# Router matmuls moved to the other PSUM bank for later batches and interleaved with attention matmuls

A Trainium2 kernel in raw Bass, reviewed for correctness before it was run.

## The reference

~~~python
import numpy as np
import jax
import jax.numpy as jnp
def _softmax(x, axis=-1):
    return jax.nn.softmax(x, axis=axis)
def _gelu(x):
    return jax.nn.gelu(x, approximate=True)
def _silu(x):
    return jax.nn.silu(x)
def _sigmoid(x):
    return jax.nn.sigmoid(x)
def _layernorm(x, axis=-1, eps=1e-05):
    m = jnp.mean(x, axis=axis, keepdims=True)
    v = jnp.var(x, axis=axis, keepdims=True)
    return (x - m) / jnp.sqrt(v + eps)
def _scatter_add(tgt, idx, src, axis=0):
    return tgt.at[idx].add(src)
def _segment_sum(src, seg, n):
    return jax.ops.segment_sum(src, seg, n)
kernel_name = 'mk_seq_preln_d1_jaxref_r8_7d34bc'
def setup_inputs(seed: int=0):
    np.random.seed(seed)
    _w = jnp.asarray
    def _L0_attn_setup():
        import jax, jax.numpy as jnp
        import numpy as np
        key = jax.random.key(seed)
        k1, k2, k3 = jax.random.split(key, 3)
        N, S, D = (8, 256, 128)
        x = jax.random.normal(k1, (N, S, D), dtype=jnp.float32)
        std = np.sqrt(2.0 / D).astype(np.float32)
        w_lhs = jax.random.normal(k2, (1, 1, D), dtype=jnp.float32) * std
        w_rhs = jax.random.normal(k3, (1, 1, D), dtype=jnp.float32) * std
        return {'x': x, 'w_lhs': w_lhs, 'w_rhs': w_rhs}
    _L0_attn_in = _L0_attn_setup()
    def _L0_ffn_setup():
        import math
        import jax, jax.numpy as jnp
        import numpy as np
        TOP_K = 2
        _GELU_C = math.sqrt(2.0 / math.pi)
        def gelu_new(x):
            return 0.5 * x * (1.0 + jnp.tanh(_GELU_C * (x + 0.044715 * x * x * x)))
        key = jax.random.key(seed)
        ks = jax.random.split(key, 6)
        B, T, C, E, H = (2, 256, 128, 8, 512)
        s_in = 1.0 / math.sqrt(C)
        s_hid = 1.0 / math.sqrt(H)
        return {'x': jax.random.normal(ks[0], (B, T, C), dtype=jnp.float32), 'router_w': jax.random.normal(ks[1], (E, C), dtype=jnp.float32) * s_in, 'w_fc': jax.random.normal(ks[2], (E, C, H), dtype=jnp.float32) * s_in, 'b_fc': jax.random.normal(ks[3], (E, H), dtype=jnp.float32) * 0.02, 'w_proj': jax.random.normal(ks[4], (E, H, C), dtype=jnp.float32) * s_hid, 'b_proj': jax.random.normal(ks[5], (E, C), dtype=jnp.float32) * 0.02}
    _L0_ffn_in = _L0_ffn_setup()
    _d = {'L0_attn_x': _L0_attn_in['x'], 'L0_attn_w_lhs': _L0_attn_in['w_lhs'], 'L0_attn_w_rhs': _L0_attn_in['w_rhs'], 'L0_ffn_router_w': _L0_ffn_in['router_w'], 'L0_ffn_w_fc': _L0_ffn_in['w_fc'], 'L0_ffn_b_fc': _L0_ffn_in['b_fc'], 'L0_ffn_w_proj': _L0_ffn_in['w_proj'], 'L0_ffn_b_proj': _L0_ffn_in['b_proj']}
    _x0 = _d['L0_attn_x']
    _d['L0_attn_x'] = jax.random.normal(jax.random.fold_in(jax.random.key(seed), 1), (4, 1024, 128), dtype=_x0.dtype)
    del _x0
    return _d
def reference(L0_attn_x, L0_attn_w_lhs, L0_attn_w_rhs, L0_ffn_router_w, L0_ffn_w_fc, L0_ffn_b_fc, L0_ffn_w_proj, L0_ffn_b_proj):
    def _L0_attn_ref(x, w_lhs, w_rhs):
        import jax, jax.numpy as jnp
        import numpy as np
        lhs = x * w_lhs
        rhs = x * w_rhs
        scores = jnp.einsum('nsd,ntd->nst', lhs, rhs)
        attn = jax.nn.softmax(scores, axis=2)
        return jnp.einsum('nst,ntd->nsd', attn, x)
    def _L0_ffn_ref(x, router_w, w_fc, b_fc, w_proj, b_proj):
        import math
        import jax, jax.numpy as jnp
        import numpy as np
        TOP_K = 2
        _GELU_C = math.sqrt(2.0 / math.pi)
        def gelu_new(x):
            return 0.5 * x * (1.0 + jnp.tanh(_GELU_C * (x + 0.044715 * x * x * x)))
        B, T, C = x.shape
        E = router_w.shape[0]
        N = B * T
        xf = x.reshape(N, C)
        logits = xf @ router_w.T
        probs = jax.nn.softmax(logits, axis=-1)
        topk_probs, topk_idx = jax.lax.top_k(probs, TOP_K)
        topk_probs = topk_probs / jnp.sum(topk_probs, axis=-1, keepdims=True)
        combine = jnp.zeros((N, E), dtype=x.dtype).at[jnp.arange(N)[:, None], topk_idx].add(topk_probs)
        h = gelu_new(jnp.einsum('nc,ech->neh', xf, w_fc) + b_fc)
        out = jnp.einsum('neh,ehc->nec', h, w_proj) + b_proj
        y = jnp.einsum('nec,ne->nc', out, combine)
        return y.reshape(B, T, C)
    x = L0_attn_x
    x = x + _L0_attn_ref(_layernorm(x, axis=-1), L0_attn_w_lhs, L0_attn_w_rhs)
    x = x + _L0_ffn_ref(_layernorm(x, axis=-1), L0_ffn_router_w, L0_ffn_w_fc, L0_ffn_b_fc, L0_ffn_w_proj, L0_ffn_b_proj)
    return x
_drawn_inputs = setup_inputs
def setup_inputs(seed=0):
    import zlib
    import numpy as np
    out = dict(_drawn_inputs(seed))
    spreads = {}
    factors = {'L0_ffn_b_fc': 6.116, 'L0_ffn_b_proj': 4.093}
    for name, (base, spread) in spreads.items():
        noise = np.random.default_rng([zlib.crc32(name.encode()), seed]).standard_normal(out[name].shape)
        drawn = base * np.exp(spread * noise) if base else spread * noise
        out[name] = jnp.asarray(drawn.astype(out[name].dtype))
    for name, factor in factors.items():
        out[name] = (out[name] * factor).astype(out[name].dtype)
    return out
~~~

## The kernel before

This version passed the check below.

Parts that the change does not touch are left out, as marked.

~~~python
import math
from contextlib import ExitStack
import concourse.bass as bass
from concourse import mybir
P = 128
F32 = mybir.dt.float32
F32R = mybir.dt.float32r
F16 = mybir.dt.float16
U32 = mybir.dt.uint32
I32 = mybir.dt.int32
ALU = mybir.AluOpType
ACT = mybir.ActivationFunctionType
AX_X = mybir.AxisListType.X
RMAX = bass.bass_isa.ReduceOp.max
EPS = 1e-5
TOP = 2.0 ** 14
def preln_attention_moe(nc, x, w_lhs, w_rhs, router_wT, w_fc, b_fc, w_proj, b_proj, out):
    NT = x.shape[1]
    D = x.shape[2]
    E = router_wT.shape[1]
    HID = w_fc.shape[2]
    HC = HID // P
    B = 4
    BT = NT // B
    S = BT * P
    N = NT * P
    K = 2
    ROW = D + 2
    H = 2
    W = H * P
    NB = 8
    NTILES = -(-((K * N + E * (W - 1)) // W) // NB) * NB
    assert (K * 2 * S - E * (W - 1)) // W >= NB and (K * 3 * S - E * (W - 1)) // W >= 2 * NB
    GROUPS = [slice(0, NB), slice(NB, 2 * NB), slice(2 * NB, NTILES)]
    NH = 4
    NR = 2 * NB
    slots = nc.dram_tensor("slots", [E * N, ROW], F32, kind="Internal").ap()
    SPARE = K * N + E * W
    results = nc.dram_tensor("results", [SPARE + NTILES * W, D], F32, kind="Internal").ap()
    assert D == P and NT % (B * 8) == 0 and E == 8
    with ExitStack() as ctx:
        def sb(name, shape, dt):
            return ctx.enter_context(nc.sbuf_tensor(name, shape, dt))
        def sem(name):
            return ctx.enter_context(nc.semaphore(name))
        TU = BT // 2
        UNITS = 2 * B
        HALF = TU * P
        AUG = D + 1 + E
        RING = 12
        assert HALF == 512 and TU == 4
        res = sb("res", [P, NT, D], F32)
        h_all = sb("h_all", [P, 2 * BT * AUG], F32)
# ... lines 54 to 127 left out
        tiles_i = sb("tiles_i", [P, E], I32)
        tiles = sb("tiles", [P, E], F32)
        ends = [sb(f"ends{i}", [P, E], F32) for i in range(4)]
        last_row = sb("last_row", [P, E], F32)
# ... lines 132 to 160 left out
        bank = [ctx.enter_context(nc.psum_tensor(f"bank{i}", [P, 512], F32)) for i in range(2)]
        sc_ps = ctx.enter_context(nc.psum_tensor("sc_ps", [P, 4, 512], F32))
        av_ps = ctx.enter_context(nc.psum_tensor("av_ps", [P, 2, 512], F32))
        att = av_ps[:, :, :].rearrange("p a (t c) -> p (a t) c", t=2)
        def rank_at(b):
            return bank[1][:, 0:(BT + 1) * E] if b + 1 < B else av_ps[:, 1, 256:256 + (BT + 1) * E]
        x0_in = sem("x0_in")
        x_in = [sem(f"x_in{i}") for i in range(B)]
# ... lines 169 to 189 left out
        rwhi_made = sem("rwhi_made")
        rwlo_made = sem("rwlo_made")
        hrw_made = sem("hrw_made")
        hrw_kept = sem("hrw_kept")
        xlogits_made = sem("xlogits_made")
        scored = sem("scored")
# ... lines 196 to 201 left out
        rows_spread = sem("rows_spread")
        again_shifted = sem("again_shifted")
        shifted = sem("shifted")
        exp_made = sem("exp_made")
        av_done = sem("av_done")
        inv_made = sem("inv_made")
# ... lines 208 to 234 left out
        w_split = sem("w_split")
        empty_made = sem("empty_made")
        emptied = sem("emptied")
        dispatched = [sem(f"dispatched{a}") for a in range(2)]
        table_made = sem("table_made")
        xs_in = [sem(f"xs_in{a}") for a in range(NB)]
        xT_made = sem("xT_made")
        first_turned = sem("first_turned")
        stepped = sem("stepped")
        gelu_done = sem("gelu_done")
        biased_made = sem("biased_made")
        gated_made = sem("gated_made")
        row_made = sem("row_made")
        returned = [sem(f"returned{a}") for a in range(NR)]
        results_in = [sem(f"results_in{b}") for b in range(B)]
        summed = sem("summed")
        added = sem("added")
        stored = sem("stored")
        block = ctx.enter_context(nc.Block())
        N_CONSTS = 22
        FIRST = [(r, c) for r in range(TU) for c in range(2)]
        SECOND = [(4, 0), (5, 0), (4, 1), (6, 0), (5, 1), (7, 0), (6, 1), (7, 1)]
        BLOCKS = FIRST + SECOND
        MAXES = len(FIRST) + len(SECOND)
        EXPS = 2 * BT
        def kept(r):
            return sc_ps[:, r % TU, :]
        def block_bank(n):
            r, c = BLOCKS[n]
            if n < len(FIRST):
                return kept(r) if c == 0 else bank[r % 2][:, :]
            return bank[(r + 1) % 2][:, :] if c == 0 else kept(r)
        def exp_source(n):
            if n < BT:
                return bank[(n // 2 + 1) % 2][:, :] if n % 2 else kept(n // 2)
            return kept(n - BT) if n < BT + TU else again[:, n - BT - TU, :]
        def exp_rows(n):
            if n < BT:
                return (n // 2, TU + n // 2)[n % 2]
            return (n - TU, n - BT - TU)[n >= BT + TU]
        SCORED_WITH = {9: 2, 11: 4, 13: 6}
        SCORED = [n for n in range(MAXES) if n not in SCORED_WITH]
        SHIFTS = BT + TU
        GROUP = 4
        def scored_at(b, n):
            return len(SCORED) * b + SCORED.index(n) + 1
        def shifted_at(b, n):
            return SHIFTS * b + n + 1
        def attended_at(m):
            return m // GROUP + 1
        def maxed_at(b, n):
            return MAXES * b + n + 1
        def exp_at(b, n):
            return EXPS * b + n + 1
        def token_tile(u, t):
            return u * TU + t
        PIECES = BT
        def piece(i):
            return raw_fc[:, i * HID:(i + 1) * HID], wfc_hi[:, i, :], wfc_lo[:, i, :]
        def over(ap, n):
            return ap.unsqueeze(1).to_broadcast([P, n, E])
        def per(ap, n):
            return ap.unsqueeze(2).to_broadcast([P, n, E])
        def make_table(eng, link, settle, group, parts=(0, 1)):
            of = GROUPS[group]
            last_group = group + 1 == len(GROUPS)
            n = of.stop - of.start
            k_, e_, row, last = tile_id[:, of], of_expert[:, of], tile_row[:, of], tile_last[:, of]
            if 0 in parts:
                link(eng.tensor_tensor(count[:, :], next_slot[:, :], region[:, :], ALU.subtract))
                yield
                settle()
                link(eng.tensor_scalar(tiles[:, :], count[:, :], float(W - 1) if last_group else 0.0, None, ALU.add))
                yield
                settle()
                link(eng.tensor_copy(tiles_i[:, :], tiles[:, :]))
                yield
                settle()
                link(eng.tensor_scalar(tiles_i[:, :], tiles_i[:, :], W.bit_length() - 1, None, ALU.logical_shift_right))
                yield
                settle()
                link(eng.tensor_copy(tiles[:, :], tiles_i[:, :]))
                yield
                settle()
                if group == 0:
                    link(eng.tensor_copy(ends[0][:, :], tiles[:, :]))
                    yield
                    settle()
                else:
                    link(eng.tensor_tensor(ends[0][:, :], tiles[:, :], used[:, :], ALU.subtract))
                    yield
                    settle()
# ... lines 327 to 337 left out
                settle()
            if 1 in parts:
                link(eng.tensor_tensor(past[:, of, :], per(k_, n), over(ends[3][:, :], n), ALU.is_ge))
                yield
                settle()
                if group == 0:
                    link(eng.tensor_scalar(offset[:, :], first[:, :], float(-W), None, ALU.mult))
                    yield
                    settle()
                else:
                    link(eng.tensor_tensor(offset[:, :], used[:, :], first[:, :], ALU.subtract))
                    yield
# ... lines 350 to 410 left out
                if not last_group:
# ... lines 412 to 417 left out
                    if group == 0:
                        link(eng.tensor_tensor(used[:, :], taken_now[:, :], offset[:, :], ALU.subtract))
                    else:
                        link(eng.tensor_tensor(taken_now[:, :], taken_now[:, :], offset[:, :], ALU.subtract))
                        yield
# ... lines 423 to 430 left out
        def later(i, least=1):
            return not isinstance(i, int) or i >= least
        def run_tiles(eng, load_experts, step, lag, ahead, between):
            for group in range(2):
# ... lines 435 to 462 left out
        DIGIT = E.bit_length() - 1
        def no_experts(first):
            pass
        def expert_loader(engine, of):
            def load_digits(turn):
                return engine.value_load(turn_experts[0:1, bass.ds(turn, 1)], min_val=0, max_val=E ** NB - 1)
            def load_experts(first):
                if isinstance(first, int) and first == NTILES:
                    of.update({-3: of[NB - 3], -2: of[NB - 2], -1: of[NB - 1]})
                    return
                turn = first // NB
                if isinstance(first, int) and first == 0:
                    digits = {0: load_digits(turn)}
                else:
                    digits = {-1: load_digits(turn - 1), 0: load_digits(turn)}
                for place in range(-3 if -1 in digits else 0, NB):
                    of[place] = (digits[place // NB] >> (DIGIT * (place % NB))) & (E - 1)
            return load_experts
        def up_ps(a, c):
            return sc_ps[:, 2 * (a % 2) + c // 2, (c % 2) * W:(c % 2 + 1) * W]
        def tile_there(k):
            return not isinstance(k, int) or 0 <= k < NTILES
        def up_at(k):
            return k + 1
        def turned_at(k):
            return k - 1 if not isinstance(k, int) else max(k - 1, 1)
        def down_at(k):
            return k + 4
        @block.sync
        def _(sp):
# ... lines 493 to 510 left out
            def load(k, a):
                start = sp.value_load(tile_start[0:1, bass.ds(k, 1)], min_val=0, max_val=E * N - W)
                if later(k, NB):
                    if isinstance(k, int) and k < NB + 3:
                        sp.wait_ge(stepped, turned_at(k - NB))
                    sp.wait_ge(row_made, k - NB + 2)
# ... lines 517 to 529 left out
        def _(pool):
# ... lines 531 to 593 left out
            EMPTY_PIECES = -(-E * H * ROW // HID)
# ... lines 595 to 619 left out
            PACE_OWN = (11, 12, 13, 14, 15)
            PACE_MAX = (0, 2, 4)
            PACE_NEXT = (0, 1, 2, 3, 4, 5, 6, 7)
            SCATTERS = K * BT
            assert len(PACE_OWN) + len(PACE_MAX) + len(PACE_NEXT) == SCATTERS
            def dispatch_own(b, part):
                for i, n in enumerate(PACE_OWN):
                    if (i >= 2) != part:
                        continue
                    pool.wait_ge(exp_made, exp_at(b + 1, n))
                    dispatch(b, i)
            def dispatch_max(b):
# ... lines 632 to 634 left out
            def dispatch_next(b, part):
                for i, n in enumerate(PACE_NEXT):
                    if i // 4 == part:
                        pool.wait_ge(exp_made, exp_at(b + 2, n))
                        dispatch(b, len(PACE_OWN) + len(PACE_MAX) + i)
            for u in range(4):
                scale(u)
            for b in range(B):
# ... lines 643 to 661 left out
                if b >= 1:
                    gate_powers(b - 1)
                if b >= 1 and b + 1 < B:
                    dispatch_own(b - 1, 0)
                if b == B - 1:
# ... lines 667 to 674 left out
                scale_ln2(2 * b)
                if b >= 1 and b + 1 < B:
                    dispatch_own(b - 1, 1)
            for i in range(2, 11):
# ... lines 679 to 685 left out
            LAST_SCATTERS = {3: range(0, 4), 4: range(4, 7), 5: range(7, 10), 6: range(10, 13), 7: range(13, SCATTERS)}
# ... lines 687 to 701 left out
        def _(act):
# ... lines 703 to 709 left out
            def high_parts(u):
                act.wait_ge(h_turned, u + 1)
                b = u // 2
                cols = slice((u % 2) * HALF, (u % 2 + 1) * HALF)
                src = bank[u % 2 if u < 2 else 0][:, :]
                act.activation(hT_hi[:, b % 2, cols], src, ACT.Copy).then_inc(hThi_made, 1)
                act.activation(q_hi[:, b % 2, cols], src, ACT.Copy, scale=w_d[:, 2:3]).then_inc(qhi_made, 1)
            def keep_rows(u):
                act.wait_ge(neg_turned, u + 1)
                act.activation(neg_rows[:, :], bank[0][:, :], ACT.Copy).then_inc(rows_made, 1)
            def keep_again(b, r):
                act.wait_ge(max_made, maxed_at(b, 2 * r + 1))
                act.activation(again[:, r, :], block_bank(2 * r + 1), ACT.Copy).then_inc(again_kept, 1)
            def exponent(b, n):
                m = EXPS * b + n
                if n < SHIFTS:
                    act.wait_ge(shifted, shifted_at(b, n))
                else:
                    act.wait_ge(again_shifted, TU * b + n - SHIFTS + 1)
                if m >= RING:
                    act.wait_ge(av_done, attended_at(m - RING))
                act.activation(probT[:, m % RING, :], exp_source(n), ACT.Exp).then_inc(exp_made, 1)
            def make_h2(u, t):
                act.wait_ge(ln2_shift, u + 1)
# ... lines 734 to 759 left out
            for b in range(B):
# ... lines 761 to 775 left out
                for n in range(BT):
                    exponent(b, n)
                    if n == 0 and b >= 1:
                        make_h2(2 * b - 2, 3)
                    if n in (1, 2, 3, 4) and b + 1 < B:
                        u, t = divmod(2 * (n - 1), TU)
                        normalise(2 * b + 2 + u, t)
                        normalise(2 * b + 2 + u, t + 1)
                    if n in (3, 5) and b == 1:
                        split_weights((n + 3) // 2)
                    if n in (3, 4, 5) and b == 2:
                        split_weights(2 + n)
                    if n >= BT - 2 and b >= 1:
                        for t in (0, 1) if n == BT - 2 else (2, 3):
                            make_h2(2 * b - 1, t)
                keep_rows(2 * b + 1)
                for n in range(BT, EXPS):
                    if n == BT + 2 and b + 1 < B:
                        high_parts(2 * b + 2)
                    if n == BT + 5 and b + 1 < B:
                        high_parts(2 * b + 3)
                    exponent(b, n)
# ... lines 798 to 801 left out
            def copy_xT(k, a):
                if isinstance(k, int) and k < 2:
                    act.wait_ge(first_turned, k + 1)
                else:
                    act.wait_ge(stepped, turned_at(k))
                act.activation(xT[:, a % NH, :], bank[a % 2][:, :].bitcast(F16)[:, 0:2 * W], ACT.Copy).then_inc(xT_made, 1)
            def gelu(k, a):
                e = expert[a]
# ... lines 810 to 816 left out
            def step(k, a):
                if tile_there(k + 2):
                    copy_xT(k + 2, (a + 2) % NB)
                if tile_there(k):
                    gelu(k, a)
                if isinstance(k, int) and k < 2:
                    for t in (0, 1) if k == 0 else (2, 3):
                        make_h2(2 * B - 1, t)
            act.activation(gelu_ready[:, :], scale_down[:, 0:1], ACT.Gelu_apprx_tanh)
            act.wait_ge(table_made, 1)
            copy_xT(0, 0)
            copy_xT(1, 1)
            run_tiles(act, expert_loader(act, expert), step, 0, 1, lambda group: act.wait_ge(table_made, group + 1))
        @block.tensor
        def _(pe):
            pe.wait_ge(consts, N_CONSTS)
            def turn_h(u):
                b = u // 2
                o = bank[u % 2 if u < 2 else 0]
                for t in range(TU):
                    pe.wait_ge(h_made, token_tile(u, t) + 1)
                    mm = pe.transpose(o[:, t * P:(t + 1) * P], h_aug[:, b % 2, (u % 2) * TU + t, 0:D], ident[:, :])
                mm.then_inc(h_turned, 1)
            def parts_made(u):
                pe.wait_ge(hThi_made, u + 1)
                pe.wait_ge(qhi_made, u + 1)
                pe.wait_ge(hTlo_made, u + 1)
                pe.wait_ge(qlo_made, u + 1)
            def score(b, n):
                r, c = BLOCKS[n]
                rows = slice(r * P, (r + 1) * P)
                cols = slice(c * HALF, (c + 1) * HALF)
                a = b % 2
                o = block_bank(n)
                pe.matmul(o, q_hi[:, a, rows], hT_hi[:, a, cols], start=True, stop=False, skip_group_check=True)
                pe.matmul(o, q_hi[:, a, rows], hT_lo[:, a, cols], start=False, stop=False, skip_group_check=True)
                mm = pe.matmul(o, q_lo[:, a, rows], hT_hi[:, a, cols], start=False, stop=True, skip_group_check=True)
                if n in SCORED:
                    mm.then_inc(scored, 1)
            def turn_negs(u):
                pe.wait_ge(negs_made, u + 1)
                for t in range(TU):
                    mm = pe.transpose(bank[0][:, t * P:(t + 1) * P], neg_cols[:, t, :], ident[:, :])
                mm.then_inc(neg_turned, 1)
            def shift_scores(n):
                pe.matmul(exp_source(n), ones_r[:, :], neg_rows[:, :], start=False, stop=True, skip_group_check=True).then_inc(shifted, 1)
            def spread_rows():
                pe.matmul(bank[1][:, :], ones_r[:, :], neg_rows[:, :], start=True, stop=True, skip_group_check=True).then_inc(rows_spread, 1)
            def attend(b, n):
                m = EXPS * b + n
                pe.wait_ge(exp_made, m + 1)
                for t in range(TU):
                    mm = pe.matmul(att[:, t, 0:AUG], probT[:, m % RING, t * P:(t + 1) * P], h_aug[:, b % 2, exp_rows(n), :],
                                   start=(n % BT == 0 and t % 2 == 0), stop=(n % BT == BT - 1), skip_group_check=True)
                if m % GROUP == GROUP - 1:
                    mm.then_inc(av_done, 1)
            def route(b):
                pe.wait_ge(rwlo_made, 1)
                for t in range(BT):
                    rows = slice(t * P, (t + 1) * P)
                    o = bank[0][:, 2 * t * E:2 * (t + 1) * E]
                    pe.matmul(o, hT_hi[:, b % 2, rows], rw_parts[:, :], start=True, stop=False, skip_group_check=True)
                    mm = pe.matmul(o[:, 0:E], hT_lo[:, b % 2, rows], rw_hi, start=False, stop=True, skip_group_check=True)
                mm.then_inc(hrw_made, 1)
            def rank_batch(b):
                rank_ps = rank_at(b)
                pe.wait_ge(taken_made, b + 1)
                pe.matmul(rank_ps[:, :], before[:, :], taken[:, :, :].rearrange("p t e -> p (t e)"), start=True, stop=False,
                          skip_group_check=True)
                for t in range(BT):
                    later_tiles = rank_ps[:, (t + 1) * E:(BT + 1) * E].rearrange("p (t e) -> p t e", e=E)
                    mm = pe.matmul(later_tiles, ones16[:, :], taken[:, t:t + 1, :].to_broadcast([P, BT - t, E]), start=False,
                                   stop=(t == BT - 1), skip_group_check=True)
                mm.then_inc(ranked, 1)
            turn_h(0)
            turn_h(1)
            for b in range(B):
                if b == 0:
                    parts_made(0)
                else:
                    pe.wait_ge(exp_made, exp_at(b - 1, 8))
                score(b, 0)
                if b == 0:
                    parts_made(1)
                else:
                    attend(b - 1, 12)
                    parts_made(2 * b + 1)
                    route(b)
                    attend(b - 1, 13)
                    pe.wait_ge(hrw_kept, b + 1)
                score(b, 1)
                if b >= 1:
                    pe.wait_ge(exp_made, exp_at(b - 1, 9))
                score(b, 2)
                if b >= 1:
                    pe.wait_ge(again_shifted, TU * b)
                score(b, 3)
                if b >= 1:
                    pe.wait_ge(exp_made, exp_at(b - 1, 10))
                score(b, 4)
                if b >= 1:
                    attend(b - 1, 14)
                pe.wait_ge(again_kept, TU * b + 1)
                score(b, 5)
                if b >= 1:
                    pe.wait_ge(exp_made, exp_at(b - 1, 11))
                score(b, 6)
                pe.wait_ge(again_kept, TU * b + 2)
                score(b, 7)
                pe.wait_ge(again_kept, TU * b + 3)
                if b == 0:
                    route(0)
                    pe.wait_ge(hrw_kept, 1)
                else:
                    attend(b - 1, 15)
                turn_negs(2 * b)
                pe.wait_ge(again_kept, TU * b + 4)
                score(b, 8)
                pe.wait_ge(rows_made, 2 * b + 1)
                shift_scores(0)
                pe.wait_ge(max_made, maxed_at(b, 8))
                shift_scores(1)
                score(b, 9)
                shift_scores(2)
                pe.wait_ge(exp_made, exp_at(b, 0))
                score(b, 10)
                if b >= 1:
                    pe.wait_ge(res_made, 2 * b)
                    pe.wait_ge(lgpart_made, 2 * b)
                attend(b, 0)
                pe.wait_ge(max_made, maxed_at(b, 9))
                shift_scores(3)
                attend(b, 1)
                pe.wait_ge(exp_made, exp_at(b, 1))
                score(b, 11)
                shift_scores(4)
                pe.wait_ge(exp_made, exp_at(b, 2))
                score(b, 12)
                attend(b, 2)
                pe.wait_ge(max_made, maxed_at(b, 11))
                shift_scores(5)
                attend(b, 3)
                pe.wait_ge(exp_made, exp_at(b, 3))
                score(b, 13)
                shift_scores(6)
                pe.wait_ge(exp_made, exp_at(b, 4))
                score(b, 14)
                attend(b, 4)
                pe.wait_ge(max_made, maxed_at(b, 13))
                shift_scores(7)
                pe.wait_ge(exp_made, exp_at(b, 6))
                score(b, 15)
                pe.wait_ge(exp_made, exp_at(b, 5))
                if b >= 1:
                    rank_batch(b - 1)
                attend(b, 5)
                attend(b, 6)
                pe.wait_ge(exp_made, exp_at(b, 7))
                turn_negs(2 * b + 1)
                attend(b, 7)
                pe.wait_ge(rows_made, 2 * b + 2)
                shift_scores(8)
# ... lines 979 to 987 left out
                pe.wait_ge(lgpart_made, 2 * b + 1)
                attend(b, 8)
                attend(b, 9)
                attend(b, 10)
                if b + 1 < B:
                    parts_made(2 * b + 2)
                    turn_h(2 * b + 3)
                attend(b, 11)
            for n in range(12, EXPS):
                attend(B - 1, n)
            expert = {}
            def turn_slots(k, a):
                pe.wait_ge(xs_in[a], 16 * (k // NB + 1))
                if later(k, 2):
                    pe.wait_ge(xT_made, k - 1)
                o = bank[a % 2][:, :].bitcast(F16)
                for part in range(2):
                    for h in range(H):
                        x = xs[a][:, h, :].bitcast(F16)[:, part * D:(part + 1) * D]
                        mm = pe.transpose(o[:, part * W + h * P:part * W + (h + 1) * P], x, ident16[:, :])
                if isinstance(k, int) and k < 2:
                    mm.then_inc(first_turned, 1)
            def up(k, a):
                e = expert[a]
# ... lines 1012 to 1014 left out
                for c in range(HC):
# ... lines 1016 to 1018 left out
                    pe.matmul(o, wfc_hi[:, e, w], xT[:, a % NH, W:2 * W], start=False, stop=False, skip_group_check=True)
                    mm = pe.matmul(o, wfc_lo[:, e, w], xT[:, a % NH, 0:W], start=False, stop=True, skip_group_check=True)
                mm.then_inc(stepped, 1)
            def down(k, a, of, last):
                e = of
                pe.wait_ge(gelu_done, k + 1)
                if isinstance(k, int) and k == 1:
                    pe.wait_ge(ranks_kept, B)
                if later(k, 2):
                    pe.wait_ge(biased_made, k - 1)
                for h in range(H):
                    s = slice(h * P, (h + 1) * P)
                    o = av_ps[:, a % 2, h * D:(h + 1) * D]
                    for c in range(HC):
                        mm = pe.matmul(o, hid[:, a % NH, c, s], wpr[:, e, c, :], start=(c == 0 and h == 0), stop=(c == HC - 1), skip_group_check=True)
                if last:
                    mm.then_inc(stepped, 1)
            def step(k, a):
                if tile_there(k + 2):
                    turn_slots(k + 2, (a + 2) % NB)
                if tile_there(k):
                    up(k, a)
                if isinstance(k, int) and k == 2:
                    rank_batch(B - 1)
                if later(k, 2):
                    down(k - 2, (a - 2) % NB, expert[a - 2], not tile_there(k + 1))
            pe.wait_ge(w_split, PIECES)
            pe.wait_ge(wpr_in, 16)
            pe.wait_ge(table_made, 1)
            turn_slots(0, 0)
            turn_slots(1, 1)
            run_tiles(pe, expert_loader(pe, expert), step, 2, 1, lambda group: pe.wait_ge(table_made, group + 1))
        @block.vector
        def _(dve):
            def take_stats(u):
                if u < 2:
                    dve.wait_ge((x0_in, x_in[0])[u], 16)
                else:
                    dve.wait_ge(x_in[u // 2], 16)
                for t in range(TU):
                    ins = dve.bn_stats(stats[:, u % 2, t, :], res[:, token_tile(u, t), :])
                ins.then_inc(stats_made, 1)
                dve.wait_ge(stats_made, u + 1)
                if u >= 2:
                    dve.wait_ge(mean_turned, u - 1)
                for t in range(TU):
                    ins = dve.bn_aggr(moments[:, u % 2, t, :], stats[:, u % 2, t, :])
                ins.then_inc(moments_made, 1)
                dve.wait_ge(moments_made, u + 1)
                if u >= 4:
                    dve.wait_ge(rstd_made, u - 3)
                dve.tensor_scalar(var_eps[:, u % 4, :], moments[:, u % 2, :, 1], EPS, None, ALU.add).then_inc(var_made, 1)
            def take_spread(u):
                dve.wait_ge(var_made, u + 1)
                dve.wait_ge(rstd_made, u + 1)
                at = slice((u % 2) * TU, (u % 2 + 1) * TU)
                dve.tensor_tensor(spread[:, (u // 2) % 2, at], var_eps[:, u % 4, :], rstd[:, u % 2, :], ALU.mult).then_inc(spread_made, 1)
            def low_parts(u):
                dve.wait_ge(hThi_made, u + 1)
                dve.wait_ge(qhi_made, u + 1)
                b = u // 2
                cols = slice((u % 2) * HALF, (u % 2 + 1) * HALF)
                src = bank[u % 2 if u < 2 else 0][:, :]
                dve.tensor_tensor(hT_lo[:, b % 2, cols], src, hT_hi[:, b % 2, cols].bitcast(F32), ALU.subtract).then_inc(hTlo_made, 1)
                dve.scalar_tensor_tensor(out=q_lo[:, b % 2, cols], in0=src, scalar=w_d[:, 2:3], in1=q_hi[:, b % 2, cols].bitcast(F32),
                                         op0=ALU.mult, op1=ALU.subtract).then_inc(qlo_made, 1)
            def keep_hrw(b):
                dve.wait_ge(hrw_made, b + 1)
                o = bank[0][:, 0:2 * BT * E].rearrange("p (t j e) -> p t e j", j=2, e=E)
                dve.tensor_reduce(h_aug[:, b % 2, :, D + 1:AUG], o, AX_X, ALU.add).then_inc(hrw_kept, 1)
                dve.wait_ge(hrw_kept, b + 1)
                dve.wait_ge(spread_made, 2 * b + 2)
                if b >= 2:
                    dve.wait_ge(lg_made, 2 * b - 2)
                dve.tensor_tensor(x_logits[:, b % 2, :, :], h_aug[:, b % 2, :, D + 1:AUG], bc(spread[:, b % 2, :], BT), ALU.mult).then_inc(xlogits_made, 1)
            chain = [0]
            def link(ins):
                chain[0] += 1
                ins.then_inc(dve_chain, 1)
                dve.wait_ge(dve_chain, chain[0])
            def find_peaks(i):
                if i == 0:
                    dve.wait_ge(wfc_in, 16)
                dve.tensor_reduce(piece_peak[:, i:i + 1], piece(i)[0], AX_X, ALU.max,
                                  apply_absolute_value=True).then_inc(piece_peaks, 1)
            def join_peaks():
                dve.wait_ge(piece_peaks, PIECES)
                dve.tensor_reduce(peak[:, :], piece_peak[:, :], AX_X, ALU.max).then_inc(peak_made, 1)
            def find_scales():
                dve.wait_ge(peaks_made, 1)
                link(dve.tensor_scalar(peaks[:, :], peaks[:, :], 2.0 ** -90, 2.0 ** 100, ALU.max, ALU.min))
                link(dve.tensor_scalar(pow2[:, :].bitcast(U32), peaks[:, :].bitcast(U32), 0x7F800000, None, ALU.bitwise_and))
                link(dve.reciprocal(scale_up[:, :], pow2[:, :]))
                link(dve.tensor_scalar(scale_up[:, :], scale_up[:, :], TOP, None, ALU.mult))
                dve.sem_inc(scales_made, 1)
                link(dve.tensor_scalar(scale_down[:, :], pow2[:, :], 1.0 / TOP, None, ALU.mult))
            def row_max(b, n):
                r, c = BLOCKS[n]
                if n in SCORED_WITH:
                    dve.wait_ge(shifted, shifted_at(b, SCORED_WITH[n]))
                else:
                    dve.wait_ge(scored, scored_at(b, n))
                dve.tensor_reduce(neg_piece[:, r // TU, r % TU, c:c + 1], block_bank(n), AX_X, ALU.max, negate=True).then_inc(max_made, 1)
            def shift_again(b, r):
                dve.wait_ge(rows_spread, b + 1)
                dve.wait_ge(again_kept, TU * b + r + 1)
                dve.tensor_tensor(again[:, r, :], again[:, r, :], bank[1][:, :], ALU.add).then_inc(again_shifted, 1)
            def join_max(u):
                b, half = divmod(u, 2)
                dve.wait_ge(max_made, maxed_at(b, (7, 15)[half]))
                dve.tensor_reduce(neg_max[:, half, :], neg_piece[:, half, :, :], AX_X, ALU.min).then_inc(neg_chain, 1)
                dve.wait_ge(neg_chain, 2 * u + 1)
                if u >= 1:
# ... lines 1132 to 1135 left out
            def bc(ap, n=BT):
                return ap.unsqueeze(2).to_broadcast([P, n, E])
            def add_attention(u):
                b, half = divmod(u, 2)
# ... lines 1140 to 1257 left out
            dve.wait_ge(rwhi_made, 1)
            dve.tensor_tensor(rw_lo, rwT[:, :], rw_hi.bitcast(F32), ALU.subtract).then_inc(rwlo_made, 1)
            dve.wait_ge(consts, N_CONSTS)
            take_spread(0)
# ... lines 1262 to 1264 left out
            for b in range(B):
                for n in range(8):
                    row_max(b, n)
                    if b >= 1 and n == 0:
                        add_logits(2 * b - 2)
                        take_stats2(2 * b - 2)
                    if b >= 1 and n == 1:
                        take_moments2(2 * b - 2)
                    if b >= 1 and n >= 6:
                        split_h2(2 * b - 2, n - 6)
                if b == 0:
# ... lines 1276 to 1284 left out
                if b >= 1:
# ... lines 1286 to 1288 left out
                    next(choose)
                else:
                    find_peaks(0)
                row_max(b, 10)
                if b >= 1:
                    take_stats2(2 * b - 1)
                else:
                    find_peaks(1)
                    find_peaks(2)
                row_max(b, 11)
                if b >= 1:
                    take_moments2(2 * b - 1)
                    next(choose)
                    next(choose)
                else:
                    find_peaks(3)
                row_max(b, 12)
                if b >= 1:
                    for _ in range(4):
                        next(choose)
                else:
                    find_peaks(4)
                    find_peaks(5)
                row_max(b, 13)
                if b >= 1:
                    for _ in choose:
                        pass
                    if b == B - 1:
                        for _ in range(4):
                            next(first_table)
                else:
                    find_peaks(6)
                row_max(b, 14)
# ... lines 1322 to 1431 left out
_INS = ['L0_attn_x', 'L0_attn_w_lhs', 'L0_attn_w_rhs', 'L0_ffn_router_w', 'L0_ffn_w_fc', 'L0_ffn_b_fc',
        'L0_ffn_w_proj', 'L0_ffn_b_proj']
def kernel(**inputs):
# ... lines 1435 to 1453 left out
    for name, a in laid.items():
        a = _np.ascontiguousarray(a)
        arrays[f"in_{name}_dram"] = a
        args.append(nc.dram_tensor(f"in_{name}_dram", a.shape, _mybir.dt.from_np(a.dtype), kind="ExternalInput").ap())
    out = nc.dram_tensor("out_0_dram", laid["x"].shape, _mybir.dt.float32, kind="ExternalOutput").ap()
    preln_attention_moe(nc, *args, out)
    r = _run(nc, [arrays], core_ids=[0])
    got = r.results[0]["out_0_dram"]
    return _np.ascontiguousarray(got.transpose(1, 0, 2)).reshape(n_b, n_s, d)
~~~

## The change

For batches after the first, the router product is accumulated in `bank[1]` instead of `bank[0]`, so the next score block in `bank[0]` need not wait until the vector engine has copied the router result out. The router matmuls are issued one token tile at a time between the four matmuls of `attend(b - 1, 12)` and `attend(b - 1, 13)`. The first four tiles run before the second half of the batch's transposed parts is waited for. The wait on `hrw_kept` moves down to the first score block that reuses `bank[1]`, and the wait on `again_shifted` moves up to the point where `bank[1]` is taken over.

~~~diff
--- before.py
+++ after.py
@@ -275,8 +275,10 @@
         SCORED_WITH = {9: 2, 11: 4, 13: 6}
         SCORED = [n for n in range(MAXES) if n not in SCORED_WITH]
         SHIFTS = BT + TU
         GROUP = 4
+        def route_bank(b):
+            return bank[0 if b == 0 else 1]
         def scored_at(b, n):
             return len(SCORED) * b + SCORED.index(n) + 1
         def shifted_at(b, n):
             return SHIFTS * b + n + 1
@@ -861,24 +863,27 @@
             def shift_scores(n):
                 pe.matmul(exp_source(n), ones_r[:, :], neg_rows[:, :], start=False, stop=True, skip_group_check=True).then_inc(shifted, 1)
             def spread_rows():
                 pe.matmul(bank[1][:, :], ones_r[:, :], neg_rows[:, :], start=True, stop=True, skip_group_check=True).then_inc(rows_spread, 1)
-            def attend(b, n):
+            def attend(b, n, parts=range(TU)):
                 m = EXPS * b + n
-                pe.wait_ge(exp_made, m + 1)
-                for t in range(TU):
+                if 0 in parts:
+                    pe.wait_ge(exp_made, m + 1)
+                for t in parts:
                     mm = pe.matmul(att[:, t, 0:AUG], probT[:, m % RING, t * P:(t + 1) * P], h_aug[:, b % 2, exp_rows(n), :],
                                    start=(n % BT == 0 and t % 2 == 0), stop=(n % BT == BT - 1), skip_group_check=True)
-                if m % GROUP == GROUP - 1:
+                if m % GROUP == GROUP - 1 and TU - 1 in parts:
                     mm.then_inc(av_done, 1)
-            def route(b):
-                pe.wait_ge(rwlo_made, 1)
-                for t in range(BT):
+            def route(b, tiles=range(BT)):
+                if 0 in tiles:
+                    pe.wait_ge(rwlo_made, 1)
+                for t in tiles:
                     rows = slice(t * P, (t + 1) * P)
-                    o = bank[0][:, 2 * t * E:2 * (t + 1) * E]
+                    o = route_bank(b)[:, 2 * t * E:2 * (t + 1) * E]
                     pe.matmul(o, hT_hi[:, b % 2, rows], rw_parts[:, :], start=True, stop=False, skip_group_check=True)
                     mm = pe.matmul(o[:, 0:E], hT_lo[:, b % 2, rows], rw_hi, start=False, stop=True, skip_group_check=True)
-                mm.then_inc(hrw_made, 1)
+                if BT - 1 in tiles:
+                    mm.then_inc(hrw_made, 1)
             def rank_batch(b):
                 rank_ps = rank_at(b)
                 pe.wait_ge(taken_made, b + 1)
                 pe.matmul(rank_ps[:, :], before[:, :], taken[:, :, :].rearrange("p t e -> p (t e)"), start=True, stop=False,
@@ -898,19 +903,22 @@
                 score(b, 0)
                 if b == 0:
                     parts_made(1)
                 else:
-                    attend(b - 1, 12)
+                    pe.wait_ge(again_shifted, TU * b)
+                    for t in range(TU):
+                        attend(b - 1, 12, (t,))
+                        route(b, (t,))
                     parts_made(2 * b + 1)
-                    route(b)
-                    attend(b - 1, 13)
-                    pe.wait_ge(hrw_kept, b + 1)
+                    for t in range(TU):
+                        attend(b - 1, 13, (t,))
+                        route(b, (TU + t,))
                 score(b, 1)
                 if b >= 1:
                     pe.wait_ge(exp_made, exp_at(b - 1, 9))
                 score(b, 2)
                 if b >= 1:
-                    pe.wait_ge(again_shifted, TU * b)
+                    pe.wait_ge(hrw_kept, b + 1)
                 score(b, 3)
                 if b >= 1:
                     pe.wait_ge(exp_made, exp_at(b - 1, 10))
                 score(b, 4)
@@ -1083,9 +1091,9 @@
                 dve.scalar_tensor_tensor(out=q_lo[:, b % 2, cols], in0=src, scalar=w_d[:, 2:3], in1=q_hi[:, b % 2, cols].bitcast(F32),
                                          op0=ALU.mult, op1=ALU.subtract).then_inc(qlo_made, 1)
             def keep_hrw(b):
                 dve.wait_ge(hrw_made, b + 1)
-                o = bank[0][:, 0:2 * BT * E].rearrange("p (t j e) -> p t e j", j=2, e=E)
+                o = route_bank(b)[:, 0:2 * BT * E].rearrange("p (t j e) -> p t e j", j=2, e=E)
                 dve.tensor_reduce(h_aug[:, b % 2, :, D + 1:AUG], o, AX_X, ALU.add).then_inc(hrw_kept, 1)
                 dve.wait_ge(hrw_kept, b + 1)
                 dve.wait_ge(spread_made, 2 * b + 2)
                 if b >= 2:
~~~

## The check

The check is the build for the chip, then a run in the instruction-level simulator with its race detector on. The run must end, and the outputs must be finite and agree with the reference within bounds. The ways it can end:

A. it passes
B. a data race: two accesses to the same memory (SBUF, PSUM or DRAM) that nothing orders, a PSUM bank conflict among them
C. a semaphore race: a wait that different increments can meet, or an increment or clear that is not ordered with a wait and can change what the wait sees
D. deadlock or hang: instructions wait on each other for ever, whether the build finds the cycle, the simulator stops, or the run times out
E. NaN or inf turns up in an output or on the way
F. wrong values: finite, but they differ from the reference by more than the check allows
G. a read of memory that was never written or still holds another tile's data, or an access out of bounds
H. the build refuses the kernel: no space, an operand or instruction that the hardware rules do not allow, or a check of the builder such as low-precision accumulation
I. the chip stops the program with an error

## The review, before the run

**`bank[1]`, taken over by `route(b)`, b = 1..3.** Its last PE writer is `spread_rows()` of batch b-1. That result is read by the four `shift_again(b-1, r)` calls on the vector engine. PE now runs `pe.wait_ge(again_shifted, TU * b)` before the first route matmul. `again_shifted` rises four times per batch, so 4b means all four reads are done. Earlier users of the bank (the source of exponent 5, and `rank_batch`) had to be finished before `spread_rows` overwrote it. `turn_h` for u >= 2, `turn_negs` and `keep_rows` use only `bank[0]`.

**`bank[1]`, given back.** The next writer is `score(b, 3)`, since `block_bank(3)` is `bank[1]`. `pe.wait_ge(hrw_kept, b + 1)` now stands directly before it. `score(b, 1)` writes `bank[0]` and `score(b, 2)` writes `sc_ps[:, 1]`, so neither touches the router result. The old `again_shifted` wait at `score(b, 3)` is covered by the earlier one.

**`bank[0]` at `score(b, 1)`.** Its last contents are `turn_h(2b+1)`, read by `high_parts` and `low_parts`. `parts_made(2 * b + 1)` still precedes the score and waits for all four products.

**Operands of the split route.** Tiles 0..3 read columns 0..511 of `hT_hi` and `hT_lo`, which is unit 2b. PE waited for that unit in the previous trip with `parts_made(2 * b + 2)`. Tiles 4..7 read unit 2b+1 and come after `parts_made(2 * b + 1)`.

**Written-bits.** Each route tile issues its `start=True` matmul over 16 columns and then its `start=False` matmul over the first 8, with nothing between them in that bank. The next tile's start clears bits, not data, as the Trainium skill's PSUM page says. The interleaved attends write `av_ps`, which is separate banks. For n = 12 and 13 `start` is false, so their accumulation continues. Eight tiles of 16 columns fill the 128 columns that `keep_hrw` reads, and both sides use `route_bank(b)`.

**Counts.** `hrw_made` rises once per batch, at tile 7. `attend` waits at part 0 only, and later parts follow in PE order. `av_done` is raised at n = 3, 7, 11 and 15, so the split attends never carry it. `route(0)` and all other attends use the default ranges and behave as before.

**`h_aug`.** `keep_hrw(b)` writes the half `b % 2`, while the interleaved attends read the other half. `attend(b, 0)` follows the moved `hrw_kept` wait in PE order. Attends of batch b-2 precede `hrw_made`.

**Deadlock, the least trusted place.** `route(b)` now needs all four shifts of batch b-1, and its last tiles need exponent 13. Before, the route needed only exponent 12, hence one shift. A cycle arises only if the vector engine queues `keep_hrw(b)` ahead of some `shift_again(b-1, r)`. That order is in the omitted tail of its loop.

The visible code argues against such an order. Exponents 13 to 15 wait on those shifts, so putting `keep_hrw` first would have held the scalar engine behind the PE route in the old version too. The visible top of the loop (`row_max`, `add_logits`, `split_h2`) contains no shift. `high_parts(2b+1)` is issued before exponent 13, so `parts_made` cannot close a cycle through it. Exponents 12 and 13 need ring space only from the attends of n = 0..3, which are long done. Moving `hrw_kept` later only loosens PE.

**Numerics.** The products and the order of addition within each group are the same. Shapes, dtypes and allocations do not change.

Chances: A 88%, B 3%, C 1%, D 6%, E 0.3%, F 1%, G 0.4%, H 0.2%, I 0.1%.
Forecast: A

## The result

The version passed the check. It also gave the right result on a Trainium2 chip.

## An earlier try

An earlier version of this change failed with a data race:

~~~text
PsumBankConflict: PSUM bank conflict (core 0): Activation READ(bank0) and the earlier PE WRITE(bank0) both use PSUM bank 0, partitions 0-31, and nothing orders them: the earlier instruction is PE instruction #158 and engine Activation is only synchronized with PE instructions through #145. Two engines may not access one 2048-byte PSUM bank within the same 32-partition quadrant at the same time, reads included and whether or not their bytes overlap (here partitions 0-127 on PE and 0-127 on Activation): the bank is one single-ported RAM per partition and the hardware does not arbitrate. On trn2 the NEFF runs to completion and NRT reports TRAINIUM_NC_ERROR_TYPE_PSUM_COLLISION (NRT_EXEC_COMPLETED_WITH_ERR, code 1004), a colliding read can return corrupted data and a colliding Activation or DVE write is mostly dropped; measured for every pairing of a PE write, an Activation read or write and a DVE read or write in one block, clean across quadrants and across banks. Order the two with a semaphore wait, or put them on different banks. (neuron-cc's scheduler fences such pairs, in a pass concourse does not run; Tile serializes the accesses to each PSUM bank.)
[cut]
~~~

From that version to this one:

~~~diff
--- before.py
+++ after.py
@@ -270,18 +270,20 @@
             return kept(n - BT) if n < BT + TU else again[:, n - BT - TU, :]
         def exp_rows(n):
             if n < BT:
                 return (n // 2, TU + n // 2)[n % 2]
             return (n - TU, n - BT - TU)[n >= BT + TU]
         SCORED_WITH = {9: 2, 11: 4, 13: 6}
         SCORED = [n for n in range(MAXES) if n not in SCORED_WITH]
         SHIFTS = BT + TU
         GROUP = 4
+        def route_bank(b):
+            return bank[0 if b == 0 else 1]
         def scored_at(b, n):
             return len(SCORED) * b + SCORED.index(n) + 1
         def shifted_at(b, n):
             return SHIFTS * b + n + 1
         def attended_at(m):
             return m // GROUP + 1
         def maxed_at(b, n):
             return MAXES * b + n + 1
         def exp_at(b, n):
@@ -870,19 +872,19 @@
                     mm = pe.matmul(att[:, t, 0:AUG], probT[:, m % RING, t * P:(t + 1) * P], h_aug[:, b % 2, exp_rows(n), :],
                                    start=(n % BT == 0 and t % 2 == 0), stop=(n % BT == BT - 1), skip_group_check=True)
                 if m % GROUP == GROUP - 1 and TU - 1 in parts:
                     mm.then_inc(av_done, 1)
             def route(b, tiles=range(BT)):
                 if 0 in tiles:
                     pe.wait_ge(rwlo_made, 1)
                 for t in tiles:
                     rows = slice(t * P, (t + 1) * P)
-                    o = bank[0][:, 2 * t * E:2 * (t + 1) * E]
+                    o = route_bank(b)[:, 2 * t * E:2 * (t + 1) * E]
                     pe.matmul(o, hT_hi[:, b % 2, rows], rw_parts[:, :], start=True, stop=False, skip_group_check=True)
                     mm = pe.matmul(o[:, 0:E], hT_lo[:, b % 2, rows], rw_hi, start=False, stop=True, skip_group_check=True)
                 if BT - 1 in tiles:
                     mm.then_inc(hrw_made, 1)
             def rank_batch(b):
                 rank_ps = rank_at(b)
                 pe.wait_ge(taken_made, b + 1)
                 pe.matmul(rank_ps[:, :], before[:, :], taken[:, :, :].rearrange("p t e -> p (t e)"), start=True, stop=False,
                           skip_group_check=True)
@@ -896,33 +898,32 @@
             for b in range(B):
                 if b == 0:
                     parts_made(0)
                 else:
                     pe.wait_ge(exp_made, exp_at(b - 1, 8))
                 score(b, 0)
                 if b == 0:
                     parts_made(1)
                 else:
+                    pe.wait_ge(again_shifted, TU * b)
                     for t in range(TU):
                         attend(b - 1, 12, (t,))
                         route(b, (t,))
                     parts_made(2 * b + 1)
                     for t in range(TU):
                         attend(b - 1, 13, (t,))
-                        if t < 2:
-                            route(b, (TU + 2 * t, TU + 2 * t + 1))
-                    pe.wait_ge(hrw_kept, b + 1)
+                        route(b, (TU + t,))
                 score(b, 1)
                 if b >= 1:
                     pe.wait_ge(exp_made, exp_at(b - 1, 9))
                 score(b, 2)
                 if b >= 1:
-                    pe.wait_ge(again_shifted, TU * b)
+                    pe.wait_ge(hrw_kept, b + 1)
                 score(b, 3)
                 if b >= 1:
                     pe.wait_ge(exp_made, exp_at(b - 1, 10))
                 score(b, 4)
                 if b >= 1:
                     attend(b - 1, 14)
                 pe.wait_ge(again_kept, TU * b + 1)
                 score(b, 5)
                 if b >= 1:
@@ -1085,19 +1086,19 @@
                 dve.wait_ge(qhi_made, u + 1)
                 b = u // 2
                 cols = slice((u % 2) * HALF, (u % 2 + 1) * HALF)
                 src = bank[u % 2 if u < 2 else 0][:, :]
                 dve.tensor_tensor(hT_lo[:, b % 2, cols], src, hT_hi[:, b % 2, cols].bitcast(F32), ALU.subtract).then_inc(hTlo_made, 1)
                 dve.scalar_tensor_tensor(out=q_lo[:, b % 2, cols], in0=src, scalar=w_d[:, 2:3], in1=q_hi[:, b % 2, cols].bitcast(F32),
                                          op0=ALU.mult, op1=ALU.subtract).then_inc(qlo_made, 1)
             def keep_hrw(b):
                 dve.wait_ge(hrw_made, b + 1)
-                o = bank[0][:, 0:2 * BT * E].rearrange("p (t j e) -> p t e j", j=2, e=E)
+                o = route_bank(b)[:, 0:2 * BT * E].rearrange("p (t j e) -> p t e j", j=2, e=E)
                 dve.tensor_reduce(h_aug[:, b % 2, :, D + 1:AUG], o, AX_X, ALU.add).then_inc(hrw_kept, 1)
                 dve.wait_ge(hrw_kept, b + 1)
                 dve.wait_ge(spread_made, 2 * b + 2)
                 if b >= 2:
                     dve.wait_ge(lg_made, 2 * b - 2)
                 dve.tensor_tensor(x_logits[:, b % 2, :, :], h_aug[:, b % 2, :, D + 1:AUG], bc(spread[:, b % 2, :], BT), ALU.mult).then_inc(xlogits_made, 1)
             chain = [0]
             def link(ins):
                 chain[0] += 1
~~~

## Which parts matter

Each of these was run through the same check:

- the change without its part at lines 902 to 906 (from `attend(b - 1, 12)`) of the kernel before: passed the check
- the change without its part at lines 912 to 912 (from `pe.wait_ge(again_shifted, TU * b)`) of the kernel before: failed with a data race ("PsumBankConflict: PSUM bank conflict (core 0): DVE READ(bank1) and the earlier PE WRITE(bank1) both use PSUM bank 1, partitions 0-31, and nothing orders them: the earlier instruction is PE instruction #185 and engine DVE is only synchronized with PE instructions through #176. Two engines may not access one 2048-byte PSUM bank within the same 32-partition quadrant at the same time, reads included and whether or not their bytes overlap (here partitions 0-127 on PE and 0-127 on DVE): the bank is one single-ported RAM per partition and the hardware does not ")

## Why

The earlier try and the run with the part at line 912 left out both count out to a named instruction, and between them they decide the two bank questions.

**Why `bank[0]` had to be given up.** The earlier try interleaved the first four route tiles in the same way but kept the route in `bank[0]`. That bank still held the transpose of unit 2b+1, which `high_parts(2b+1)` reads on the scalar engine. The four early tiles run before `parts_made(2 * b + 1)`, and the last wait on the scalar engine in front of them is exponent 12. In the scalar engine's order, `high_parts(2 * b + 3)` of trip b-1 comes before exponent 13 and after exponent 12, so that wait does not order its reads.

The numbers fit if omitted lines 979 to 987 hold eight PE instructions. Counting matmuls and transposes, trip 0 then ends `turn_h(3)` at #145 and `attend(0, 11)` at #149. `score(1, 0)` ends at #152, and the first two attend-and-route pairs take #153 to #158. The message names exactly #145 and #158. Moving the route to `bank[1]` removes this conflict. `score(b, 1)`, the next writer of `bank[0]`, still stands behind `parts_made(2 * b + 1)`.

**Giving `bank[1]` back.** In this version the eight pairs run from #153 to #176, so the last matmul of tile 7, which raises `hrw_made`, is #176. `score(1, 1)`, `score(1, 2)` and `score(1, 3)` take three each, ending at #185. With the part at line 912 left out, a DVE read of bank 1 that is ordered only through #176 met PE's #185. That is `keep_hrw(1)` reading while `score(1, 3)` writes. `pe.wait_ge(hrw_kept, b + 1)` directly before `score(b, 3)` closes it. `score(b, 1)` and `score(b, 2)` go to `bank[0]` and `sc_ps`, so the wait can safely stand that late.

**Taking `bank[1]` over.** Its last readers before the route are the four `shift_again` calls of batch b-1. Before the first route tile PE runs `pe.wait_ge(again_shifted, TU * b)`, and 4b is the count after all four.

The run without lines 902 to 906 had no PE wait on `again_shifted` in the printed lines, and it passed. There the whole route came after `parts_made(2 * b + 1)`. Exponent 12 carries only the first shift. Of the visible waits, that leaves `hTlo_made` and `qlo_made` from the vector engine, whose `low_parts(2b+1)` would then follow the shifts in that engine's order. The call sites are omitted, so this is an inference.

In the new order, tiles 0 to 3 run before that wait, so the explicit wait is the visible line that protects them. Removing it alone was not run.

**Operands and accumulation.** Tiles 0 to 3 read columns of unit 2b, awaited in the previous trip. Tiles 4 to 7 read unit 2b+1, after its wait. Each tile's starting matmul is followed in the same bank by its own accumulating one. The attends in between write `av_ps`, with `start` false for n = 12 and 13.

**Counts.** `hrw_made` is raised only at tile 7, once per batch. `av_done` never falls on n = 12 or 13. Raising `hrw_made` per call of `route` would release `keep_hrw` before its columns were written (not run).

**Deadlock.** The run ended, so the vector engine does not hold `keep_hrw(b)` ahead of the shifts in a closing way. Its loop tail is omitted, and the text does not show the order directly.

## On a chip

The version also gave the right result on a Trainium2 chip, so that question is closed for the run reported. The Trainium skill's PSUM page says that a colliding read can return wrong data near the edge of the overlap window without any error, so bank safety rests on the semaphore order in the code and not on one clean chip run.

## The review in hindsight

The forecast was right. The deciding steps were the two hand-overs of `bank[1]`: `again_shifted` at 4b before the first route tile, and `hrw_kept` directly before `score(b, 3)`. The run with line 912 left out confirms the second as necessary.

There is one real flaw, in the deadlock paragraph: "Before, the route needed only exponent 12, hence one shift." The old `route(b)` also followed `parts_made(2 * b + 1)`, which waits on `hTlo_made` and `qlo_made` from the vector engine. The run without lines 902 to 906 passed with the route in `bank[1]` and no direct wait on the shifts, which suggests that this wait already came after all four. The new dependency was therefore probably smaller than the review made it. Its argument that the old version would have held the scalar engine speaks of delay and does not by itself exclude a cycle.

The review also did not say why the route had to leave `bank[0]`. The place of `high_parts(2 * b + 3)` between exponents 12 and 13 shows it, and the review used only that it comes before exponent 13, for the deadlock question.

## What to carry to other kernels

When a PE write is moved earlier past a wait, list every reader that the wait was covering for the target PSUM bank; the earlier try here lost its ordering with the scalar engine's read of `bank[0]` that way. When a result moves to another bank, move its release wait to the next writer of that bank, since leaving the old semaphore there produced a bank conflict. Check both hand-overs by bank and quadrant, because the Trainium skill's PSUM page says the hardware does not arbitrate. A wait on one instruction of an engine says nothing about work queued after it on that engine.
